# GRU gate matmuls in split float32r: hi/lo copies of weights, state and message, with the gate pipeline re-staged around them

A Trainium2 kernel in raw Bass, reviewed for correctness before it was run.

## The reference

~~~python
import numpy as np
import jax
import jax.numpy as jnp
def _softmax(x, axis=-1):
    return jax.nn.softmax(x, axis=axis)
def _gelu(x):
    return jax.nn.gelu(x, approximate=True)
def _silu(x):
    return jax.nn.silu(x)
def _sigmoid(x):
    return jax.nn.sigmoid(x)
def _layernorm(x, axis=-1, eps=1e-05):
    m = jnp.mean(x, axis=axis, keepdims=True)
    v = jnp.var(x, axis=axis, keepdims=True)
    return (x - m) / jnp.sqrt(v + eps)
def _scatter_add(tgt, idx, src, axis=0):
    return tgt.at[idx].add(src)
def _segment_sum(src, seg, n):
    return jax.ops.segment_sum(src, seg, n)
kernel_name = 'mk_adj_resnorm_d2_adj_r2_b7542e'
def setup_inputs(seed: int=0):
    np.random.seed(seed)
    _w = jnp.asarray
    def _rec_inputs():
        import jax
        import jax.numpy as jnp
        _gk = jax.random.key(seed)
        x = -0.000929 + 1 * jax.random.normal(jax.random.fold_in(_gk, 1), (8192, 128), jnp.float32)
        _w = (1.0 + jnp.arange(8192, dtype=jnp.float32)) ** (-0.5)
        _w = _w / _w.mean()
        _pij = jnp.clip(0.000488281 * _w[:, None] * _w[None, :], 0.0, 1.0)
        _a = jax.random.uniform(jax.random.fold_in(_gk, 2), (8192, 8192)) < _pij
        _a = jnp.logical_or(_a, jnp.eye(8192, dtype=bool))
        _af = _a.astype(jnp.float32)
        _af = _af * jax.random.uniform(jax.random.fold_in(_gk, 3), (8192, 8192), jnp.float32, 0.05, 1)
        adj = _af
        return (x, adj)
    x, adj = _rec_inputs()
    def _L0_gnn_setup():
        import jax, jax.numpy as jnp
        import numpy as np
        EPS = 1e-06
        key = jax.random.key(seed)
        k1, k2, k3 = jax.random.split(key, 3)
        N, F_IN, F_OUT = (4096, 128, 128)
        x = jax.random.normal(k1, (N, F_IN), dtype=jnp.float32)
        adj = jax.random.uniform(k2, (N, N), dtype=jnp.float32)
        stdv = 1.0 / np.sqrt(F_OUT)
        weight = jax.random.uniform(k3, (F_IN, F_OUT), dtype=jnp.float32, minval=-stdv, maxval=stdv)
        return {'x': x, 'adj': adj, 'weight': weight}
    _L0_gnn_all = _L0_gnn_setup()
    _L0_gnn_in = {k: v for k, v in _L0_gnn_all.items() if k in ('weight',)}
    del _L0_gnn_all
    def _L1_gnn_setup():
        import jax, jax.numpy as jnp
        import numpy as np
        N, DIM = (8192, 128)
        def _gru_cell(x, h, W_ih, W_hh, b_ih, b_hh):
            gi = x @ W_ih.T + b_ih
            gh = h @ W_hh.T + b_hh
            i_r, i_z, i_n = jnp.split(gi, 3, axis=-1)
            h_r, h_z, h_n = jnp.split(gh, 3, axis=-1)
            r = jax.nn.sigmoid(i_r + h_r)
            z = jax.nn.sigmoid(i_z + h_z)
            n = jnp.tanh(i_n + r * h_n)
            return (1.0 - z) * n + z * h
        key = jax.random.key(seed)
        ks = jax.random.split(key, 8)
        states = jax.random.normal(ks[0], (N, DIM), dtype=jnp.float32)
        adj = jax.random.uniform(ks[1], (N, N), dtype=jnp.float32)
        s = 1.0 / np.sqrt(DIM)
        W_msg = jax.random.uniform(ks[2], (DIM, DIM), minval=-s, maxval=s, dtype=jnp.float32)
        b_msg = jax.random.uniform(ks[3], (DIM,), minval=-s, maxval=s, dtype=jnp.float32)
        W_ih = jax.random.uniform(ks[4], (3 * DIM, DIM), minval=-s, maxval=s, dtype=jnp.float32)
        W_hh = jax.random.uniform(ks[5], (3 * DIM, DIM), minval=-s, maxval=s, dtype=jnp.float32)
        b_ih = jax.random.uniform(ks[6], (3 * DIM,), minval=-s, maxval=s, dtype=jnp.float32)
        b_hh = jax.random.uniform(ks[7], (3 * DIM,), minval=-s, maxval=s, dtype=jnp.float32)
        return {'states': states, 'adj': adj, 'W_msg': W_msg, 'b_msg': b_msg, 'W_ih': W_ih, 'W_hh': W_hh, 'b_ih': b_ih, 'b_hh': b_hh}
    _L1_gnn_all = _L1_gnn_setup()
    _L1_gnn_in = {k: v for k, v in _L1_gnn_all.items() if k in ('W_msg', 'b_msg', 'W_ih', 'W_hh', 'b_ih', 'b_hh')}
    del _L1_gnn_all
    return {'x': x, 'adj': adj, 'L0_gnn_weight': _L0_gnn_in['weight'], 'L1_gnn_W_msg': _L1_gnn_in['W_msg'], 'L1_gnn_b_msg': _L1_gnn_in['b_msg'], 'L1_gnn_W_ih': _L1_gnn_in['W_ih'], 'L1_gnn_W_hh': _L1_gnn_in['W_hh'], 'L1_gnn_b_ih': _L1_gnn_in['b_ih'], 'L1_gnn_b_hh': _L1_gnn_in['b_hh']}
def reference(x, adj, L0_gnn_weight, L1_gnn_W_msg, L1_gnn_b_msg, L1_gnn_W_ih, L1_gnn_W_hh, L1_gnn_b_ih, L1_gnn_b_hh):
    import jax
    import jax.numpy as jnp
    def _L0_gnn_ref(x, adj, weight):
        import jax, jax.numpy as jnp
        import numpy as np
        EPS = 1e-06
        N = adj.shape[0]
        a_tilde = adj + jnp.eye(N, dtype=adj.dtype)
        d_inv_sqrt = jax.lax.rsqrt(jnp.sum(adj, axis=1) + EPS)
        adj_norm = d_inv_sqrt[:, None] * a_tilde * d_inv_sqrt[None, :]
        support = x @ weight
        return adj_norm @ support
    def _L1_gnn_ref(states, adj, W_msg, b_msg, W_ih, W_hh, b_ih, b_hh):
        import jax, jax.numpy as jnp
        import numpy as np
        N, DIM = (8192, 128)
        def _gru_cell(x, h, W_ih, W_hh, b_ih, b_hh):
            gi = x @ W_ih.T + b_ih
            gh = h @ W_hh.T + b_hh
            i_r, i_z, i_n = jnp.split(gi, 3, axis=-1)
            h_r, h_z, h_n = jnp.split(gh, 3, axis=-1)
            r = jax.nn.sigmoid(i_r + h_r)
            z = jax.nn.sigmoid(i_z + h_z)
            n = jnp.tanh(i_n + r * h_n)
            return (1.0 - z) * n + z * h
        agg = adj @ states
        msg = jax.nn.relu(agg @ W_msg.T + b_msg)
        return _gru_cell(msg, states, W_ih, W_hh, b_ih, b_hh)
    x = _layernorm(x + _L0_gnn_ref(x, adj, L0_gnn_weight), axis=-1)
    x = _layernorm(x + _L1_gnn_ref(x, adj, L1_gnn_W_msg, L1_gnn_b_msg, L1_gnn_W_ih, L1_gnn_W_hh, L1_gnn_b_ih, L1_gnn_b_hh), axis=-1)
    return x
_drawn_inputs = setup_inputs
def setup_inputs(seed=0):
    import zlib
    import numpy as np
    out = dict(_drawn_inputs(seed))
    spreads = {}
    factors = {'L1_gnn_b_msg': 8.0, 'L1_gnn_b_ih': 3.22, 'L1_gnn_b_hh': 5.087}
    for name, (base, spread) in spreads.items():
        noise = np.random.default_rng([zlib.crc32(name.encode()), seed]).standard_normal(out[name].shape)
        drawn = base * np.exp(spread * noise) if base else spread * noise
        out[name] = jnp.asarray(drawn.astype(out[name].dtype))
    for name, factor in factors.items():
        out[name] = (out[name] * factor).astype(out[name].dtype)
    return out
~~~

## The kernel before

This version passed the check below.

Parts that the change does not touch are left out, as marked.

~~~python
import concourse.bass as bass
from concourse import mybir
from contextlib import ExitStack
def gnn_resnorm_kernel(nc, adj_blocks, x_t, x, w0, wmsg_t, b_msg, wih_t, whh_t, b_ih, b_hh, out):
    f32, f32r = mybir.dt.float32, mybir.dt.float32r
    ALU, ACT = mybir.AluOpType, mybir.ActivationFunctionType
    D = 128
    N = x.shape[0]
    W = 512
    NT = N // W
    KC = W // 128
    LN_EPS, DEG_EPS = 1e-5, 1e-6
    NP, NU, WP = N // 1024, 32, 1024
    BAND = (0, 2)
    LATE = 3
    def kept_unit(P, j):
        return j // 4 == P or (P in BAND and j // 4 == P + 1)
    def early_unit(P, j):
        return j // 4 < P or kept_unit(P, j)
    def early(i, k):
        return early_unit(i // 2, 2 * k)
    def stage_products(P):
# ... lines 23 to 52 left out
    LANDS, REUSE = 0.93, 0.6
    SUM, SUM_LOW, SUM_FIRST, FOLD, ADD = 0.92, 1.0, 0.8, 0.5, 0.52
    PRODUCT, SELF, DEGREES, SUPPORT, FEATURE, EVICT, MARGIN = 1.38, 0.72, 0.68, 0.72, 1.9, 0.56, 0.8
# ... lines 56 to 71 left out
    while at_pe < len(pe_work) or at_sum < NT1:
# ... lines 73 to 87 left out
        if at_pe < len(pe_work):
            kind, of = pe_work[at_pe]
            if kind == "product":
                g = group_of[of]
                needs = [landed.get(at1[of])] + [left.get(g - 2)] * (g >= 2 and groups[g][1][0] == of)
            else:
                needs = [{"support": xt_there, "degrees": folded, "features": featured}[kind].get(of)]
            if None not in needs:
                ready.append((max([now["pe"]] + needs), 2, kind, of))
        if to_fold is not None:
            ready.append((now["dve"], -1, "fold", to_fold))
        elif at_sum in landed:
# ... lines 100 to 115 left out
        elif kind == "product":
            now["pe"] = multiplied[of] = begin + PRODUCT + (SELF if of[1] == 4 * of[0] else 0)
            g = group_of[of]
            if groups[g][1][-1] == of:
                if g < NP:
                    left[g] = now["pe"] + EVICT
                else:
                    ended_groups[g] = now["pe"] + MARGIN
        elif kind == "degrees":
# ... lines 125 to 130 left out
        elif kind == "sum":
            P = stage_of[of]
            now["dve"] = begin + (SUM_FIRST if of == own_first[P] else SUM if T1[of][0] == P else
                                  SUM / 2 if T1[of][1] == 0 else SUM_LOW)
            summed[of] = now["dve"]
            at_sum += 1
            if row_ends[T1[of][0]] == of:
                to_fold = T1[of][0]
        elif kind == "fold":
            now["dve"] = folded[of] = begin + FOLD
            to_fold = None
        else:
            now["dve"] = left[of] = begin + ADD
            add_after[of] = at_sum - 1
# ... lines 145 to 154 left out
    whole = [i for i in range(NT) if all(early(i, k) for k in range(NT))]
    rows2 = [i for i in range(NT - 1, -1, -1) if i not in whole]
    rows3 = [15, 0, 14, 1, 13, 2, 12, 3, 11, 4, 10, 5, 9, 6, 8, 7]
    T2 = [(i, k) for i in rows2 for k in range(NT - 1, -1, -1) if not early(i, k)]
    N2 = len(T2)
    end2 = {i: max(n for n, t in enumerate(T2) if t[0] == i) for i in rows2}
    start2 = {i: min(n for n, t in enumerate(T2) if t[0] == i) for i in rows2}
    T2 += [(i, k) for i in rows3 for k in range(NT - 1, -1, -1) if early(i, k)]
    NN = len(T2)
    end3 = {i: max(n for n in range(N2, NN) if T2[n][0] == i) for i in rows3}
    start3 = {i: min(n for n in range(N2, NN) if T2[n][0] == i) for i in rows3}
    gru_at, g = {}, -100
    for i in rows3:
        g = max(end3[i], g + 9)
        gru_at[i] = g
    TAIL = gru_at[rows3[-1]] + 17 - NN
    norm_rows = whole[::-1] + rows2
    norm_no = {i: q for q, i in enumerate(norm_rows)}
    gru_no = {i: q for q, i in enumerate(rows3)}
    def normed_row(n, d):
        return next((i for i in rows2 if end2[i] + d == n), None)
    def gru_row(n, d):
        return next((i for i in rows3 if gru_at[i] + d == n), None)
    RING2, RING3 = [0, 1, 2, 3], [0, 1, 2, 3, 15, 16]
    slot_of2, before2, loads2 = [], [], []
    held2, count2 = {}, {s: count.get(s, 0) for s in RING3}
    for n in range(NN):
        if n < N2:
            s = RING2[n % 4]
        else:
            first = (N2 % 4)
            order = [(first + j) % 4 for j in range(4)] + [15, 16]
            s = order[(n - N2) % 6]
        slot_of2.append(s)
        before2.append(held2.get(s))
# ... lines 190 to 192 left out
    NHI = 3
    x_rows = x.rearrange("(t p) f -> p t f", p=128)
    out_rows = out.rearrange("(t p) f -> p t f", p=128)
    ctx = ExitStack()
    with ctx:
        def sb(name, shape, dt=f32, at=ctx):
            return at.enter_context(nc.sbuf_tensor(name, shape, dt))
        def sem(name):
            return ctx.enter_context(nc.semaphore(name))
        part = sb("part", [128, N])
        with ExitStack() as s:
            kept = sb("kept", [128, 8, KC * W], at=s)
        x1s = sb("x1s", [128, N // 128, 2, D], f32r)
        with ExitStack() as s:
            pool3 = sb("pool3", [128, 3, KC * W], at=s)
        hi = sb("hi", [128, NHI, KC, W], f32r)
        with ExitStack() as s:
            feat0 = sb("feat0", [128, N // 128, D], at=s)
        tall = sb("tall", [128, W])
        xin = sb("xin", [128, 2, KC, D])
        with ExitStack() as s:
            more = sb("more", [128, 2, KC * W], at=s)
        more_lo = sb("more_lo", [128, 2, KC, W], f32r)
        x1t = sb("x1t", [128, 2, W])
        msgt = sb("msgt", [128, W])
        gr = sb("gr", [128, W])
        gz = sb("gz", [128, W])
        with ExitStack() as s:
            ring = sb("ring", [128, 4, KC * W], at=s)
        lo = sb("lo", [128, 4, KC, W], f32r)
        with ExitStack() as s:
            colsum = sb("colsum", [128, 2, WP], at=s)
            xt = sb("xt", [128, WP], at=s)
        with ExitStack() as s:
            f0 = sb("f0", [128, 2, KC, 2, D], f32r, at=s)
        gn = sb("gn", [128, W])
        newt = sb("newt", [128, W])
        sb("gap", [128, 4, W])
        y = sb("y", [128, 2, KC, D])
        csum = y[:, :, :, :].rearrange("p a c d -> p (a c d)")
        def row_sums(R):
            return feat0[:, R * WP // 128:(R + 1) * WP // 128, :].rearrange("p c d -> p (c d)")
        stats = sb("stats", [128, 2, KC, 6])
        mv = sb("mv", [128, 2, KC, 2])
        var = sb("var", [128, 2, KC, 1])
        rstd = sb("rstd", [128, 2, KC, 1])
        dege = sb("dege", [128, WP // 128])
        dinv = sb("dinv", [128, N // 128])
        mhalf = sb("mhalf", [128, WP // 128])
        eps_ln = sb("eps_ln", [128, KC, 1])
        ones = sb("ones", [128, 1])
        ident = sb("ident", [128, 128])
        identr = sb("identr", [128, 128], f32r)
        w0_s = sb("w0_s", [128, D])
        wmsg_s = sb("wmsg_s", [128, D])
        wih_s = sb("wih_s", [128, 3 * D])
        whh_s = sb("whh_s", [128, 3 * D])
        bmsg_s = sb("bmsg_s", [128, 1])
        bih_s = sb("bih_s", [128, 3])
        bhh_s = sb("bhh_s", [128, 3])
        brz = sb("brz", [128, 2])
        weights = [(w0_s[:, :], w0), (wmsg_s[:, :], wmsg_t), (wih_s[:, :], wih_t), (whh_s[:, :], whh_t),
                   (bmsg_s[:, :], b_msg), (bih_s[:, :], b_ih), (bhh_s[:, :], b_hh)]
        NW = len(weights)
        bank = [ctx.enter_context(nc.psum_tensor(f"bank{i}", [128, W], f32)) for i in range(8)]
        p_supp, p_deg = (bank[4], bank[5]), bank[7]
        acc0, acc1, tr = (bank[0], bank[7]), (bank[6], bank[1]), (bank[4], bank[5])
        p_x, p_rows, p_r, p_z, p_in, p_hn = bank[4], bank[5], bank[0], bank[7], bank[2], bank[3]
        def slot(s):
            if s < 4:
                return ring[:, s]
            if s < 12:
                return kept[:, s - 4]
            if s < 15:
                return pool3[:, s - 12]
            return more[:, s - 15]
        def raw(s):
            return slot(s).rearrange("p (c r) -> p c r", c=KC)
        def unit(s):
            return slot(s).rearrange("p (u r) -> p u r", u=2)
        def group_bank(g, h):
            return bank[(g + len(groups)) % 2 * 2 + h]
        def low(n):
            s = slot_of2[n]
            return lo[:, s] if s < 4 else more_lo[:, s - 15]
        slot_in = [sem(f"slot_in{s}") for s in range(17)]
        xt_in = sem("xt_in")
        xin_in = [sem(f"xin_in{s}") for s in range(2)]
        stored = [sem(f"stored{s}") for s in range(2)]
        weights_in = sem("weights_in")
        consts, zeroed = sem("consts"), sem("zeroed")
        fold_done, added, brz_ready = sem("fold_done"), sem("added"), sem("brz_ready")
        sum_done, csum_ready, deg_done, deg_ready, dinv_ready = (
            sem("sum_done"), sem("csum_ready"), sem("deg_done"), sem("deg_ready"), sem("dinv_ready"))
        supp_done, feat0_ready, prod_done, evicted, half_done, last_added = (
            sem("supp_done"), sem("feat0_ready"), sem("prod_done"), sem("evicted"), sem("half_done"),
            sem("last_added"))
        hi_ready, lo_ready, tile_done = sem("hi_ready"), sem("lo_ready"), sem("tile_done")
        first_done, tall_ready, turned = sem("first_done"), sem("tall_ready"), sem("turned")
        y_ready, stats_ready, var_ready, veps_ready, rstd_ready = (
            sem("y_ready"), sem("stats_ready"), sem("var_ready"), sem("veps_ready"), sem("rstd_ready"))
        x1_ready, x1_hi_ready, x1_whole, spilled = (
            sem("x1_ready"), sem("x1_hi_ready"), sem("x1_whole"), sem("spilled"))
        agg_ready, x1t_done, x1t_ready = sem("agg_ready"), sem("x1t_done"), sem("x1t_ready")
        msg_done, msg_ready, gates_done, rz_ready = (
            sem("msg_done"), sem("msg_ready"), sem("gates_done"), sem("rz_ready"))
        nmul_done, npre_ready, n_ready = sem("nmul_done"), sem("npre_ready"), sem("n_ready")
        diff_done, new_ready, rows_done = sem("diff_done"), sem("new_ready"), sem("rows_done")
        out_ready = sem("out_ready")
        def group_left(eng, g):
            if g < NP:
                eng.wait_ge(evicted, g + 1)
            else:
                eng.wait_ge(added, g + 1 - NP)
        block = ctx.enter_context(nc.Block())
        @block.sync
        def _(sp):
            def load(s, i, k):
                P, Q, rows = i // 2, k // 2, (i % 2) * W
                for h in range(2):
                    src = adj_blocks[P * 8 + (P - Q) % 8, 2 * (k % 2) + h, :, :, rows:rows + W]
# ... lines 314 to 322 left out
            for n, (P, j) in enumerate(T1):
                if before1[n] is not None:
                    slot_free1(before1[n])
                s = slot_of1[n]
# ... lines 327 to 329 left out
            for n, (i, k) in enumerate(T2):
                s = slot_of2[n]
                if before2[n] is not None:
                    sp.wait_ge(tile_done, before2[n] + 1)
                elif s in held:
                    slot_free1(held[s])
                else:
                    sp.wait_ge(lo_ready, N2)
                load(s, i, k)
        @block.tensor
        def _(pe):
            def support(P):
# ... lines 342 to 344 left out
                for c in range(WP // 128):
                    mm = pe.matmul(p_supp[c // KC][:, (c % KC) * D:(c % KC + 1) * D], xt[:, c * 128:(c + 1) * 128],
                                   w0_s[:, :], start=True, stop=True)
                mm.then_inc(supp_done, 1)
            def degrees(P):
# ... lines 350 to 352 left out
                for b in range(WP // 128):
                    mm = pe.matmul(p_deg[:, b:b + 1], csum[:, b * 128:(b + 1) * 128], ones[:, :], start=True, stop=True)
                mm.then_inc(deg_done, 1)
            def product(P, j):
# ... lines 357 to 363 left out
                for u in range(2):
                    for h in range(2):
                        mm = pe.matmul(group_bank(g, h)[:, :], feat0[:, j * 2 + u, :],
                                       unit(slot_of1[n])[:, u, h * W:(h + 1) * W],
                                       start=begins and u == 0 and j != 4 * P,
                                       stop=ends and u == 1, skip_group_check=True)
                mm.then_inc(prod_done, 1)
            def add_self(P, g, begins):
                for c in range(WP // 128):
                    pe.matmul(group_bank(g, c // KC)[:, c % KC * 128:(c % KC + 1) * 128],
                              feat0[:, P * WP // 128 + c, :], ident[:, :],
                              start=begins and c % KC == 0, stop=False, skip_group_check=True)
            pe.wait_ge(consts, 2)
            pe.wait_ge(zeroed, 3)
            pe.wait_ge(weights_in, NW * 16)
            support(0)
            def half_product(P, j, h):
# ... lines 381 to 383 left out
                for u in range(2):
                    mm = pe.matmul(group_bank(g, h)[:, :], feat0[:, j * 2 + u, :],
                                   unit(slot_of1[n])[:, u, h * W:(h + 1) * W], start=False,
                                   stop=j == 4 * P + 3 and u == 1, skip_group_check=True)
                if h == 0:
                    mm.then_inc(prod_done, 1)
# ... lines 390 to 402 left out
            last = NP - 1
            add_self(last, group_of[(last, 4 * last)], False)
            for R, j in burst[last]:
                half_product(R, j, 1)
            for R, j in burst[last][:2]:
                half_product(R, j, 0)
            def layer(n, stationary, acc, start, stop):
                for c in range(KC):
                    fh, fl = stationary(c)
                    ah, al = hi[:, n % NHI, c, :], low(n)[:, c, :]
                    pe.matmul(acc[:, :], fh, ah, start=start and c == 0, stop=False, skip_group_check=True)
                    pe.matmul(acc[:, :], fh, al, start=False, stop=False, skip_group_check=True)
                    mm = pe.matmul(acc[:, :], fl, ah, start=False, stop=stop and c == KC - 1, skip_group_check=True)
                return mm
            def layer0(n):
                i, k = T2[n]
# ... lines 419 to 428 left out
            def layer1(n):
                i, k = T2[n]
                if n >= N2:
                    j = len(rows2) + rows3.index(i)
                    begin, stop = n == start3[i], n == end3[i]
                    pe.wait_ge(lo_ready, n + 1)
                else:
                    j = rows2.index(i)
                    begin, stop = n == start2[i], n == end2[i]
# ... lines 438 to 441 left out
                if begin and j >= len(rows2) + 2:
                    pe.wait_ge(agg_ready, j - len(rows2) - 1)
                pe.wait_ge(x1_whole, norm_no[k] + 1)
                layer(n, lambda c: (x1s[:, k * KC + c, 0, :], x1s[:, k * KC + c, 1, :]), acc1[j % 2],
                      begin, stop).then_inc(tile_done, 1)
            def turn(i):
                q = norm_no[i]
                if i in whole:
                    pe.wait_ge(last_added, q + 1)
                else:
                    pe.wait_ge(tall_ready, rows2.index(i) + 1)
                if q >= 2:
                    pe.wait_ge(y_ready, q - 1)
                for c in range(KC):
                    of = part[:, i * W + c * 128:i * W + (c + 1) * 128] if i in whole else tall[:, c * 128:(c + 1) * 128]
                    mm = pe.transpose(tr[q % 2][:, c * D:(c + 1) * D], of, ident[:, :])
                mm.then_inc(turned, 1)
            def x1t_step(i):
                g = gru_no[i]
                if g == 0:
                    pe.wait_ge(y_ready, NT)
                else:
                    pe.wait_ge(msg_ready, g)
                for c in range(KC):
                    pe.matmul(p_x[:, c * 128:(c + 1) * 128], x1s[:, i * KC + c, 0, :], identr[:, :], start=True, stop=False,
                              skip_group_check=True)
                    mm = pe.matmul(p_x[:, c * 128:(c + 1) * 128], x1s[:, i * KC + c, 1, :], identr[:, :], start=False,
                                   stop=True, skip_group_check=True)
                mm.then_inc(x1t_done, 1)
            def msg_step(i):
                g = gru_no[i]
                pe.wait_ge(agg_ready, g + 1)
                pe.wait_ge(x1t_ready, g + 1)
                pe.matmul(p_x[:, :], wmsg_s[:, :], tall[:, :], start=True, stop=True).then_inc(msg_done, 1)
                h = x1t[:, g % 2, :]
                if g:
                    pe.wait_ge(npre_ready, g)
                pe.matmul(p_r[:, :], whh_s[:, 0:D], h, start=True, stop=False)
                pe.matmul(p_z[:, :], whh_s[:, D:2 * D], h, start=True, stop=False)
                pe.matmul(p_hn[:, :], whh_s[:, 2 * D:3 * D], h, start=True, stop=True)
            def gates_step(i):
                g = gru_no[i]
                pe.wait_ge(msg_ready, g + 1)
                pe.matmul(p_r[:, :], wih_s[:, 0:D], msgt[:, :], start=False, stop=True)
                pe.matmul(p_z[:, :], wih_s[:, D:2 * D], msgt[:, :], start=False, stop=True)
                pe.matmul(p_in[:, :], wih_s[:, 2 * D:3 * D], msgt[:, :], start=True, stop=True).then_inc(gates_done, 1)
            def rows_step(i):
                g = gru_no[i]
                pe.wait_ge(new_ready, g + 1)
                if g:
                    pe.wait_ge(out_ready, g)
                for c in range(KC):
                    mm = pe.transpose(p_rows[:, c * D:(c + 1) * D], newt[:, c * 128:(c + 1) * 128], ident[:, :])
                mm.then_inc(rows_done, 1)
            turn(whole[1])
            for R, j in burst[last][2:]:
                half_product(R, j, 0)
            layer0(0)
            turn(whole[0])
            layer0(1)
            layer1(0)
            for n in range(1, NN + TAIL):
                if 2 <= n < N2:
                    layer0(n)
                i = normed_row(n, 1)
                if i is not None:
                    turn(i)
                if n < NN:
                    layer1(n)
                i = gru_row(n, 1)
                if i is not None:
                    x1t_step(i)
                i = gru_row(n, 3)
                if i is not None:
                    msg_step(i)
                i = gru_row(n, 5)
                if i is not None:
                    gates_step(i)
                i = gru_row(n, 11)
                if i is not None:
                    rows_step(i)
        @block.scalar
        def _(act):
            for dst, src in weights:
                act.dma_start(dst, src).then_inc(weights_in, 16)
            def feature(P):
                t0 = P * WP // 128
                act.wait_ge(deg_done, P + 1)
                act.activation(dege[:, :], p_deg[:, 0:WP // 128], ACT.Copy, bias=DEG_EPS).then_inc(deg_ready, 1)
                act.wait_ge(supp_done, P + 1)
                act.wait_ge(dinv_ready, P + 1)
                for c in range(WP // 128):
                    ins = act.activation(feat0[:, t0 + c, :], p_supp[c // KC][:, (c % KC) * D:(c % KC + 1) * D], ACT.Copy,
                                         scale=dinv[:, t0 + c:t0 + c + 1])
                ins.then_inc(feat0_ready, 1)
            def evict(g):
                R, units = groups[g]
                act.wait_ge(prod_done, product_no[units[-1]])
                for h in range(2):
                    i = 2 * R + h
                    ins = act.activation(part[:, i * W:(i + 1) * W], group_bank(g, h)[:, :], ACT.Copy)
                ins.then_inc(evicted, 1)
            def hi_tile(n):
                act.wait_ge(slot_in[slot_of2[n]], loads2[n] * 16)
                if n < NHI:
                    act.wait_ge(sum_done, held[12 + n] + 1)
                    if early_unit(*T1[held[12 + n]]):
                        act.wait_ge(prod_done, product_no[T1[held[12 + n]]])
                else:
                    act.wait_ge(tile_done, n - NHI + 1)
                ins = act.activation(hi[:, n % NHI], raw(slot_of2[n]), ACT.Copy)
                if n >= N2:
                    ins.then_inc(hi_ready, 1)
            def hi_f0(n):
                i, k = T2[n]
                if n < N2:
                    if n == 0:
                        act.wait_ge(feat0_ready, NP)
                    if n >= 2:
                        act.wait_ge(first_done, n - 1)
                    act.activation(f0[:, n % 2, :, 0, :], feat0[:, k * KC:(k + 1) * KC, :], ACT.Copy)\
                        .then_inc(hi_ready, 1)
            def x1_hi(i):
                q = norm_no[i]
                act.wait_ge(x1_ready, q + 1)
                act.activation(x1s[:, i * KC:(i + 1) * KC, 0, :], y[:, q % 2], ACT.Copy).then_inc(x1_hi_ready, 1)
            def spill(i):
                j = rows2.index(i)
                act.wait_ge(tile_done, end2[i] + 1)
                act.wait_ge(tall_ready, j + 1)
                act.activation(part[:, i * W:(i + 1) * W], acc1[j % 2][:, :], ACT.Copy).then_inc(spilled, 1)
            def x1t_step(i):
                g = gru_no[i]
                act.wait_ge(x1t_done, g + 1)
                if g >= 2:
                    act.wait_ge(new_ready, g - 1)
                act.activation(x1t[:, g % 2, :], p_x[:, :], ACT.Copy).then_inc(x1t_ready, 1)
            def msg_step(i):
                act.wait_ge(msg_done, gru_no[i] + 1)
                act.activation(msgt[:, :], p_x[:, :], ACT.Relu, bias=bmsg_s[:, 0:1]).then_inc(msg_ready, 1)
            def rz_step(i):
                act.wait_ge(brz_ready, 1)
                act.wait_ge(gates_done, gru_no[i] + 1)
                act.activation(gr[:, :], p_r[:, :], ACT.Sigmoid, bias=brz[:, 0:1])
                act.activation(gz[:, :], p_z[:, :], ACT.Sigmoid, bias=brz[:, 1:2], scale=-1.0).then_inc(rz_ready, 1)
            def n_step(i):
                act.wait_ge(npre_ready, gru_no[i] + 1)
                act.activation(gn[:, :], gn[:, :], ACT.Tanh, bias=bih_s[:, 2:3]).then_inc(n_ready, 1)
            for P in range(NP):
                feature(P)
                for g in {0: range(0, NP - 1), 1: [NP - 1]}.get(P, []):
                    evict(g)
            for n in range(2):
                hi_tile(n)
                hi_f0(n)
            hi_tile(2)
            x1_hi(whole[1])
            hi_f0(2)
            x1_hi(whole[0])
            for n in range(3, NN + TAIL):
                if n < NN:
                    hi_tile(n)
                    hi_f0(n)
                i = normed_row(n, 3)
                if i is not None:
                    spill(i)
                i = normed_row(n, 5)
                if i is not None:
                    x1_hi(i)
                i = gru_row(n, 5)
                if i is not None:
                    x1t_step(i)
                i = gru_row(n, 6)
                if i is not None:
                    msg_step(i)
                i = gru_row(n, 9)
                if i is not None:
                    rz_step(i)
                i = gru_row(n, 11)
                if i is not None:
                    n_step(i)
        @block.vector
        def _(dve):
            dve.memset(ones[:, :], 1.0).then_inc(zeroed, 1)
            dve.memset(mhalf[:, :], -0.5).then_inc(zeroed, 1)
            dve.memset(eps_ln[:, :, :], LN_EPS).then_inc(zeroed, 1)
            dve.wait_ge(consts, 2)
            dve.tensor_copy(identr[:, :], ident[:, :])
            def flat(tile):
                return tile.rearrange("p c r -> p (c r)")
            cs = flat(colsum[:, :, :])
            folds = 0
# ... lines 634 to 642 left out
            for P in range(NP):
                own = [t for t in stage_units(P) if t[0] == P]
                for R, j in stage_units(P):
# ... lines 646 to 650 left out
                    if (R, j) == own[0]:
                        if P:
                            dve.wait_ge(csum_ready, P)
                        if P < 2:
                            dve.tensor_copy(cs, slot(slot_of1[n])).then_inc(sum_done, 1)
                        else:
                            dve.tensor_tensor(colsum[:, 0, :], row_sums(P), of[:, 0, :], ALU.add)
                            dve.tensor_copy(colsum[:, 1, :], of[:, 1, :]).then_inc(sum_done, 1)
                    elif R == P:
                        dve.tensor_tensor(cs, cs, slot(slot_of1[n]), ALU.add).then_inc(sum_done, 1)
                    elif j == 0:
                        dve.tensor_tensor(row_sums(R), of[:, 0, :], of[:, 1, :], ALU.add).then_inc(sum_done, 1)
                    else:
                        dve.tensor_tensor(row_sums(R), row_sums(R), of[:, 0, :], ALU.add).then_inc(fold_done, 1)
                        folds += 1
# ... lines 666 to 672 left out
                    for g in range(NP, len(groups) - 1):
                        if add_after[g] == n and n < NT1 - 1:
                            add_group(g)
            dve.wait_ge(weights_in, NW * 16)
            dve.tensor_tensor(brz[:, 0:1], bih_s[:, 0:1], bhh_s[:, 0:1], ALU.add)
            dve.scalar_tensor_tensor(brz[:, 1:2], bih_s[:, 1:2], -1.0, bhh_s[:, 1:2], ALU.mult, ALU.subtract)\
               .then_inc(brz_ready, 1)
            def split_lo(n):
                i, k = T2[n]
                dve.wait_ge(hi_ready, n + 1)
                ins = dve.tensor_tensor(flat(low(n)), flat(raw(slot_of2[n])), flat(hi[:, n % NHI]).bitcast(f32),
                                        ALU.subtract)
                if n < N2:
                    ins = dve.tensor_tensor(f0[:, n % 2, :, 1, :], feat0[:, k * KC:(k + 1) * KC, :],
                                            f0[:, n % 2, :, 0, :].bitcast(f32), ALU.subtract)
                ins.then_inc(lo_ready, 1)
            def norm_stats(at, src):
                for c in range(KC):
                    ins = dve.bn_stats(stats[:, at % 2, c, :], src(c))
                ins.then_inc(stats_ready, 1)
                dve.wait_ge(stats_ready, at + 1)
                for c in range(KC):
                    ins = dve.bn_aggr(mv[:, at % 2, c, :], stats[:, at % 2, c, :])
                ins.then_inc(var_ready, 1)
            def normalize(at, src, dst):
                dve.wait_ge(rstd_ready, at + 1)
                for c in range(KC):
                    ins = dve.tensor_scalar(dst(c), src(c), mv[:, at % 2, c, 0:1], rstd[:, at % 2, c, :],
                                            ALU.subtract, ALU.mult)
                return ins
            def tall_step(i):
                j = rows2.index(i)
# ... lines 705 to 723 left out
            def x1_lo(i):
                q = norm_no[i]
                dve.wait_ge(x1_hi_ready, q + 1)
                dve.tensor_tensor(x1s[:, i * KC:(i + 1) * KC, 1, :], y[:, q % 2],
                                  x1s[:, i * KC:(i + 1) * KC, 0, :].bitcast(f32), ALU.subtract).then_inc(x1_whole, 1)
            def agg_step(i):
                g = gru_no[i]
                acc = acc1[(len(rows2) + g) % 2]
                dve.wait_ge(tile_done, end3[i] + 1)
                if g:
                    dve.wait_ge(msg_done, g)
                if i in whole:
                    ins = dve.tensor_copy(tall[:, :], acc[:, :])
                else:
                    dve.wait_ge(spilled, rows2.index(i) + 1)
                    ins = dve.tensor_tensor(tall[:, :], part[:, i * W:(i + 1) * W], acc[:, :], ALU.add)
                ins.then_inc(agg_ready, 1)
            def npre_step(i):
                g = gru_no[i]
                dve.wait_ge(rz_ready, g + 1)
                if g:
                    dve.wait_ge(diff_done, 2 * g)
                dve.scalar_tensor_tensor(gn[:, :], p_hn[:, :], bhh_s[:, 2:3], gr[:, :], ALU.add, ALU.mult)\
                   .then_inc(nmul_done, 1)
                dve.wait_ge(nmul_done, g + 1)
                dve.tensor_tensor(gn[:, :], gn[:, :], p_in[:, :], ALU.add).then_inc(npre_ready, 1)
            def new_step(i):
                g = gru_no[i]
                h = x1t[:, g % 2, :]
                dve.wait_ge(n_ready, g + 1)
                if g:
                    dve.wait_ge(rows_done, g)
                dve.tensor_tensor(newt[:, :], h, gn[:, :], ALU.subtract).then_inc(diff_done, 1)
                dve.wait_ge(diff_done, 2 * g + 1)
                dve.tensor_tensor(newt[:, :], newt[:, :], gz[:, :], ALU.mult).then_inc(diff_done, 1)
                dve.wait_ge(diff_done, 2 * g + 2)
                dve.scalar_tensor_tensor(newt[:, :], h, 2.0, newt[:, :], ALU.mult, ALU.subtract).then_inc(new_ready, 1)
            def out_stats(i):
                g = gru_no[i]
                dve.wait_ge(rows_done, g + 1)
                norm_stats(NT + g, lambda c: p_rows[:, c * D:(c + 1) * D])
            def out_step(i):
                g = gru_no[i]
                if g >= 2:
                    dve.wait_ge(stored[g % 2], (g // 2) * 16)
                normalize(NT + g, lambda c: p_rows[:, c * D:(c + 1) * D], lambda c: y[:, g % 2, c, :])\
                    .then_inc(out_ready, 1)
            def add_half(h):
                g = len(groups) - 1
                if h == 1:
                    dve.wait_ge(half_done, 1)
                else:
                    dve.wait_ge(prod_done, len(products))
                rows = part[:, (2 * groups[g][0] + h) * W:(2 * groups[g][0] + h + 1) * W]
# ... lines 778 to 791 left out
            for n in range(2, NN + TAIL):
                if n < NN:
                    split_lo(n)
                i = normed_row(n, 2)
                if i is not None:
                    tall_step(i)
                i = normed_row(n, 3)
                if i is not None:
                    row_step(i)
                i = normed_row(n, 4)
                if i is not None:
                    x1_step(i)
                i = normed_row(n, 5)
                if i is not None:
                    x1_lo(i)
                i = gru_row(n, 3)
                if i is not None:
                    agg_step(i)
                i = gru_row(n, 9)
                if i is not None:
                    npre_step(i)
                i = gru_row(n, 11)
                if i is not None:
                    new_step(i)
                i = gru_row(n, 14)
                if i is not None:
                    out_stats(i)
                i = gru_row(n, 16)
                if i is not None:
                    out_step(i)
        @block.gpsimd
        def _(pool):
            pool.memset(ident[:, :], 0.0).then_inc(consts, 1)
            pool.wait_ge(consts, 1)
# ... lines 826 to 832 left out
            def load_rows(q):
                i = norm_rows[q]
                if q < 2:
                    pool.wait_ge(prod_done, product_no[(NP - 1, 5)])
                else:
                    pool.wait_ge(y_ready, q - 1)
                pool.dma_start(xin[:, q % 2], x_rows[:, i * KC:(i + 1) * KC, :]).then_inc(xin_in[q % 2], 16)
            def deviation(at):
                pool.wait_ge(var_ready, at + 1)
                pool.tensor_tensor(var[:, at % 2], mv[:, at % 2, :, 1:2], eps_ln[:, :, :], ALU.add).then_inc(veps_ready, 1)
                pool.wait_ge(veps_ready, at + 1)
                pool.tensor_tensor(rstd[:, at % 2], var[:, at % 2], mhalf[:, 0:KC].rearrange("p (c o) -> p c o", o=1), ALU.pow)\
                    .then_inc(rstd_ready, 1)
            load_rows(0)
# ... lines 847 to 857 left out
def kernel(x, adj, L0_gnn_weight, L1_gnn_W_msg, L1_gnn_b_msg, L1_gnn_W_ih, L1_gnn_W_hh, L1_gnn_b_ih, L1_gnn_b_hh):
    import numpy as np
    import concourse.bacc as bacc
    from concourse.bass_utils import run_bass_kernel_spmd
    W, NP, D = 1024, 8, 128
# ... lines 863 to 879 left out
    }
    nc = bacc.Bacc("TRN2", target_bir_lowering=False, num_devices=1)
    aps = {n: nc.dram_tensor(n, v.shape, mybir.dt.from_np(v.dtype), kind="ExternalInput").ap()
           for n, v in arrays.items()}
    out = nc.dram_tensor("out", (NP * W, D), mybir.dt.float32, kind="ExternalOutput").ap()
    gnn_resnorm_kernel(nc, **aps, out=out)
    return run_bass_kernel_spmd(nc, [arrays], core_ids=[0]).results[0]["out"]
~~~

## The change

The six gate products of the GRU ran as plain fp32 matmuls. The change runs each as three float32r matmuls (hi·hi, hi·lo, lo·hi), the same scheme `layer` uses for the adjacency products, so accuracy stays near fp32 while TensorE does cheaper passes. ScalarE writes the rounded hi halves and VectorE subtracts to get the lo halves. To fit SBUF, `x1t` becomes single-buffered and `x1th` takes the half it frees, the lo halves of message and weights overwrite their fp32 sources, and the other new tiles use the old `gap`. The gate steps move by a tile or two to make room for the splits.

~~~diff
--- before.py
+++ after.py
@@ -212,10 +212,13 @@
         xin = sb("xin", [128, 2, KC, D])
         with ExitStack() as s:
             more = sb("more", [128, 2, KC * W], at=s)
         more_lo = sb("more_lo", [128, 2, KC, W], f32r)
-        x1t = sb("x1t", [128, 2, W])
-        msgt = sb("msgt", [128, W])
+        x1t = sb("x1t", [128, W])
+        x1th = sb("x1th", [128, W], f32r)
+        with ExitStack() as s:
+            msgt = sb("msgt", [128, W], at=s)
+        msgl = sb("msgl", [128, W], f32r)
         gr = sb("gr", [128, W])
         gz = sb("gz", [128, W])
         with ExitStack() as s:
             ring = sb("ring", [128, 4, KC * W], at=s)
@@ -226,9 +229,13 @@
         with ExitStack() as s:
             f0 = sb("f0", [128, 2, KC, 2, D], f32r, at=s)
         gn = sb("gn", [128, W])
         newt = sb("newt", [128, W])
-        sb("gap", [128, 4, W])
+        x1tl = sb("x1tl", [128, W], f32r)
+        msgh = sb("msgh", [128, W], f32r)
+        wihh_s = sb("wihh_s", [128, 3 * D], f32r)
+        whhh_s = sb("whhh_s", [128, 3 * D], f32r)
+        sb("gap", [128, 2 * D])
         y = sb("y", [128, 2, KC, D])
         csum = y[:, :, :, :].rearrange("p a c d -> p (a c d)")
         def row_sums(R):
             return feat0[:, R * WP // 128:(R + 1) * WP // 128, :].rearrange("p c d -> p (c d)")
@@ -244,10 +251,14 @@
         ident = sb("ident", [128, 128])
         identr = sb("identr", [128, 128], f32r)
         w0_s = sb("w0_s", [128, D])
         wmsg_s = sb("wmsg_s", [128, D])
-        wih_s = sb("wih_s", [128, 3 * D])
-        whh_s = sb("whh_s", [128, 3 * D])
+        with ExitStack() as s:
+            wih_s = sb("wih_s", [128, 3 * D], at=s)
+        wihl_s = sb("wihl_s", [128, 3 * D], f32r)
+        with ExitStack() as s:
+            whh_s = sb("whh_s", [128, 3 * D], at=s)
+        whhl_s = sb("whhl_s", [128, 3 * D], f32r)
         bmsg_s = sb("bmsg_s", [128, 1])
         bih_s = sb("bih_s", [128, 3])
         bhh_s = sb("bhh_s", [128, 3])
         brz = sb("brz", [128, 2])
@@ -292,11 +303,13 @@
         y_ready, stats_ready, var_ready, veps_ready, rstd_ready = (
             sem("y_ready"), sem("stats_ready"), sem("var_ready"), sem("veps_ready"), sem("rstd_ready"))
         x1_ready, x1_hi_ready, x1_whole, spilled = (
             sem("x1_ready"), sem("x1_hi_ready"), sem("x1_whole"), sem("spilled"))
-        agg_ready, x1t_done, x1t_ready = sem("agg_ready"), sem("x1t_done"), sem("x1t_ready")
-        msg_done, msg_ready, gates_done, rz_ready = (
-            sem("msg_done"), sem("msg_ready"), sem("gates_done"), sem("rz_ready"))
+        agg_ready, x1t_done, x1t_ready, x1t_split = (
+            sem("agg_ready"), sem("x1t_done"), sem("x1t_ready"), sem("x1t_split"))
+        w_hi_ready, w_split, h_done = sem("w_hi_ready"), sem("w_split"), sem("h_done")
+        msg_done, msg_ready, msg_split, gates_done, rz_ready = (
+            sem("msg_done"), sem("msg_ready"), sem("msg_split"), sem("gates_done"), sem("rz_ready"))
         nmul_done, npre_ready, n_ready = sem("nmul_done"), sem("npre_ready"), sem("n_ready")
         diff_done, new_ready, rows_done = sem("diff_done"), sem("new_ready"), sem("rows_done")
         out_ready = sem("out_ready")
         def group_left(eng, g):
@@ -460,9 +473,9 @@
                 g = gru_no[i]
                 if g == 0:
                     pe.wait_ge(y_ready, NT)
                 else:
-                    pe.wait_ge(msg_ready, g)
+                    pe.wait_ge(msg_ready, 2 * g)
                 for c in range(KC):
                     pe.matmul(p_x[:, c * 128:(c + 1) * 128], x1s[:, i * KC + c, 0, :], identr[:, :], start=True, stop=False,
                               skip_group_check=True)
                     mm = pe.matmul(p_x[:, c * 128:(c + 1) * 128], x1s[:, i * KC + c, 1, :], identr[:, :], start=False,
@@ -472,20 +485,29 @@
                 g = gru_no[i]
                 pe.wait_ge(agg_ready, g + 1)
                 pe.wait_ge(x1t_ready, g + 1)
                 pe.matmul(p_x[:, :], wmsg_s[:, :], tall[:, :], start=True, stop=True).then_inc(msg_done, 1)
-                h = x1t[:, g % 2, :]
+            def gate(acc, wh, wl, q, xh, xl, start, stop):
+                cols = slice(q * D, (q + 1) * D)
+                pe.matmul(acc[:, :], wh[:, cols], xh, start=start, stop=False, skip_group_check=True)
+                pe.matmul(acc[:, :], wh[:, cols], xl, start=False, stop=False, skip_group_check=True)
+                return pe.matmul(acc[:, :], wl[:, cols], xh, start=False, stop=stop, skip_group_check=True)
+            def h_step(i):
+                g = gru_no[i]
+                pe.wait_ge(x1t_split, g + 1)
                 if g:
                     pe.wait_ge(npre_ready, g)
-                pe.matmul(p_r[:, :], whh_s[:, 0:D], h, start=True, stop=False)
-                pe.matmul(p_z[:, :], whh_s[:, D:2 * D], h, start=True, stop=False)
-                pe.matmul(p_hn[:, :], whh_s[:, 2 * D:3 * D], h, start=True, stop=True)
+                else:
+                    pe.wait_ge(w_split, 1)
+                gate(p_r, whhh_s, whhl_s, 0, x1th[:, :], x1tl[:, :], True, False)
+                gate(p_z, whhh_s, whhl_s, 1, x1th[:, :], x1tl[:, :], True, False)
+                gate(p_hn, whhh_s, whhl_s, 2, x1th[:, :], x1tl[:, :], True, True).then_inc(h_done, 1)
             def gates_step(i):
                 g = gru_no[i]
-                pe.wait_ge(msg_ready, g + 1)
-                pe.matmul(p_r[:, :], wih_s[:, 0:D], msgt[:, :], start=False, stop=True)
-                pe.matmul(p_z[:, :], wih_s[:, D:2 * D], msgt[:, :], start=False, stop=True)
-                pe.matmul(p_in[:, :], wih_s[:, 2 * D:3 * D], msgt[:, :], start=True, stop=True).then_inc(gates_done, 1)
+                pe.wait_ge(msg_split, g + 1)
+                gate(p_r, wihh_s, wihl_s, 0, msgh[:, :], msgl[:, :], False, True)
+                gate(p_z, wihh_s, wihl_s, 1, msgh[:, :], msgl[:, :], False, True)
+                gate(p_in, wihh_s, wihl_s, 2, msgh[:, :], msgl[:, :], True, True).then_inc(gates_done, 1)
             def rows_step(i):
                 g = gru_no[i]
                 pe.wait_ge(new_ready, g + 1)
                 if g:
@@ -510,12 +532,15 @@
                     layer1(n)
                 i = gru_row(n, 1)
                 if i is not None:
                     x1t_step(i)
-                i = gru_row(n, 3)
+                i = gru_row(n, 4)
                 if i is not None:
                     msg_step(i)
                 i = gru_row(n, 5)
+                if i is not None:
+                    h_step(i)
+                i = gru_row(n, 6)
                 if i is not None:
                     gates_step(i)
                 i = gru_row(n, 11)
                 if i is not None:
@@ -569,17 +594,27 @@
                 j = rows2.index(i)
                 act.wait_ge(tile_done, end2[i] + 1)
                 act.wait_ge(tall_ready, j + 1)
                 act.activation(part[:, i * W:(i + 1) * W], acc1[j % 2][:, :], ACT.Copy).then_inc(spilled, 1)
+            def split_weights():
+                act.wait_ge(weights_in, NW * 16)
+                act.activation(wihh_s[:, :], wih_s[:, :], ACT.Copy)
+                act.activation(whhh_s[:, :], whh_s[:, :], ACT.Copy).then_inc(w_hi_ready, 1)
             def x1t_step(i):
                 g = gru_no[i]
                 act.wait_ge(x1t_done, g + 1)
-                if g >= 2:
-                    act.wait_ge(new_ready, g - 1)
-                act.activation(x1t[:, g % 2, :], p_x[:, :], ACT.Copy).then_inc(x1t_ready, 1)
+                if g:
+                    act.wait_ge(new_ready, g)
+                    act.wait_ge(h_done, g)
+                act.activation(x1t[:, :], p_x[:, :], ACT.Copy)
+                act.activation(x1th[:, :], p_x[:, :], ACT.Copy).then_inc(x1t_ready, 1)
             def msg_step(i):
-                act.wait_ge(msg_done, gru_no[i] + 1)
+                g = gru_no[i]
+                act.wait_ge(msg_done, g + 1)
+                if g:
+                    act.wait_ge(gates_done, g)
                 act.activation(msgt[:, :], p_x[:, :], ACT.Relu, bias=bmsg_s[:, 0:1]).then_inc(msg_ready, 1)
+                act.activation(msgh[:, :], p_x[:, :], ACT.Relu, bias=bmsg_s[:, 0:1]).then_inc(msg_ready, 1)
             def rz_step(i):
                 act.wait_ge(brz_ready, 1)
                 act.wait_ge(gates_done, gru_no[i] + 1)
                 act.activation(gr[:, :], p_r[:, :], ACT.Sigmoid, bias=brz[:, 0:1])
@@ -607,12 +642,14 @@
                     spill(i)
                 i = normed_row(n, 5)
                 if i is not None:
                     x1_hi(i)
+                if n == N2 // 4:
+                    split_weights()
                 i = gru_row(n, 5)
                 if i is not None:
                     x1t_step(i)
-                i = gru_row(n, 6)
+                i = gru_row(n, 7)
                 if i is not None:
                     msg_step(i)
                 i = gru_row(n, 9)
                 if i is not None:
@@ -737,8 +774,20 @@
                 else:
                     dve.wait_ge(spilled, rows2.index(i) + 1)
                     ins = dve.tensor_tensor(tall[:, :], part[:, i * W:(i + 1) * W], acc[:, :], ALU.add)
                 ins.then_inc(agg_ready, 1)
+            def split_weights():
+                dve.wait_ge(w_hi_ready, 1)
+                dve.tensor_tensor(wihl_s[:, :], wih_s[:, :], wihh_s[:, :].bitcast(f32), ALU.subtract)
+                dve.tensor_tensor(whhl_s[:, :], whh_s[:, :], whhh_s[:, :].bitcast(f32), ALU.subtract).then_inc(w_split, 1)
+            def x1t_lo(i):
+                g = gru_no[i]
+                dve.wait_ge(x1t_ready, g + 1)
+                dve.tensor_tensor(x1tl[:, :], x1t[:, :], x1th[:, :].bitcast(f32), ALU.subtract).then_inc(x1t_split, 1)
+            def msg_lo(i):
+                g = gru_no[i]
+                dve.wait_ge(msg_ready, 2 * g + 2)
+                dve.tensor_tensor(msgl[:, :], msgt[:, :], msgh[:, :].bitcast(f32), ALU.subtract).then_inc(msg_split, 1)
             def npre_step(i):
                 g = gru_no[i]
                 dve.wait_ge(rz_ready, g + 1)
                 if g:
@@ -748,9 +797,9 @@
                 dve.wait_ge(nmul_done, g + 1)
                 dve.tensor_tensor(gn[:, :], gn[:, :], p_in[:, :], ALU.add).then_inc(npre_ready, 1)
             def new_step(i):
                 g = gru_no[i]
-                h = x1t[:, g % 2, :]
+                h = x1t[:, :]
                 dve.wait_ge(n_ready, g + 1)
                 if g:
                     dve.wait_ge(rows_done, g)
                 dve.tensor_tensor(newt[:, :], h, gn[:, :], ALU.subtract).then_inc(diff_done, 1)
@@ -806,8 +855,16 @@
                     x1_lo(i)
                 i = gru_row(n, 3)
                 if i is not None:
                     agg_step(i)
+                if n == N2 // 4:
+                    split_weights()
+                i = gru_row(n, 5)
+                if i is not None:
+                    x1t_lo(i)
+                i = gru_row(n, 7)
+                if i is not None:
+                    msg_lo(i)
                 i = gru_row(n, 9)
                 if i is not None:
                     npre_step(i)
                 i = gru_row(n, 11)
~~~

## The check

The check is the build for the chip, then a run in the instruction-level simulator with its race detector on. The run must end, and the outputs must be finite and agree with the reference within bounds. The ways it can end:

A. it passes
B. a data race: two accesses to the same memory (SBUF, PSUM or DRAM) that nothing orders, a PSUM bank conflict among them
C. a semaphore race: a wait that different increments can meet, or an increment or clear that is not ordered with a wait and can change what the wait sees
D. deadlock or hang: instructions wait on each other for ever, whether the build finds the cycle, the simulator stops, or the run times out
E. NaN or inf turns up in an output or on the way
F. wrong values: finite, but they differ from the reference by more than the check allows
G. a read of memory that was never written or still holds another tile's data, or an access out of bounds
H. the build refuses the kernel: no space, an operand or instruction that the hardware rules do not allow, or a check of the builder such as low-precision accumulation
I. the chip stops the program with an error

## The review, before the run

**Layout.**
- The `feat0` overlay held `x1t` 4096 + `msgt` 2048 bytes. It now holds `x1t` 2048, `x1th` 2048 and `msgt`/`msgl` 2048, so `gr`, `gz` and `ring` do not move.
- The `colsum`+`xt` overlay is 12288 bytes. `gn`, `newt`, `x1tl`, `msgh` take 4×2048, `wihh_s`, `whhh_s` 2×1536, gap 1024: 12288, so `y` stays put.
- `f0` is 8192 bytes and ends where `wihh_s` begins. The weight halves written at n = 26, while `f0` is live, overlay only `xt`. Its last reader is `support(7)`, and ScalarE has passed `act.wait_ge(supp_done, P + 1)` for P = 7.
- `x1tl` and `msgh` overlay `f0`. Their first writes follow `x1t_done` and `msg_done`, which PE issues after every `layer0`.

**Weights.** ScalarE waits `weights_in` and writes both hi tiles. VectorE waits `w_hi_ready` before overwriting `wih_s`/`whh_s` in place. PE waits `w_split` at g = 0. Both loops reach n = N2//4 = 26 exactly once.

**x1t, now one buffer (least trusted place).** ScalarE's write for row g waits `new_ready, g` (last VectorE read of row g-1) and `h_done, g` (PE reads of `x1th`/`x1tl`). `h_done` also implies `x1t_split`, so `x1t_lo` has finished. VectorE writes `x1tl` after `x1t_ready, g + 1`, which follows that `h_done` wait.

**Message.** `msgt`/`msgh` are rewritten after `gates_done, g`. `msg_lo` overwrites `msgt` only after `msg_ready, 2 * g + 2`, so both Relu passes are done. PE reuses `p_x` after `msg_ready, 2 * g`, matching two increments per row. The shown waits were all updated. The omitted sections precede the GRU or handle loads and stores, and are unlikely to wait on it.

**PSUM.**
- `p_r`/`p_z` open in `h_step` and close in `gates_step`; only other banks (`acc1` on 6 and 1) are written between.
- Each gate sets `start` only on its first matmul, so no partial sum is cleared.
- `h_step` waits `npre_ready, g`, which covers ScalarE's reads of `p_r`/`p_z` and VectorE's of `p_hn`/`p_in`.
- `p_x` is rewritten by `msg_step` after `x1t_ready`, incremented on the second copy.

**Deadlock.** N2 = 104, NN = 256, and GRU rows start at least 9 tiles apart. With row base G:
- PE at G+4 waits for ScalarE at G+5, whose `hi_tile(G+5)` needs only `layer1(G+2)`.
- PE `h_step` at G+5 waits for `x1t_lo` at VectorE G+5, which needs the same ScalarE step.
- PE `gates_step` at G+6 waits for `msg_lo` at VectorE G+7. That needs `hi_tile(G+7)`, hence `layer1(G+4)`, plus `msg_done` from G+4. Both are already issued.
- ScalarE's tighter `new_ready, g` wait at G+5 needs the previous row's `new_step`, at VectorE G+2 when spacing is 9. That needs `n_step` at ScalarE G+2 and an older `rows_done`.
- `rows_step` at G+11 needs the previous `out_step`, at VectorE G+7 or earlier.
- TAIL = 17 reaches n = 272 = 256+16, covering the last row's `out_step`.

No cycle found.

**WAR on gr and gz.** PE's previous `rows_step` waited `new_ready` before this row's gates, and ScalarE now waits it directly. `npre_ready` covers `gr`.

**Build and dtype.** Each new float32r matmul pairs two float32r operands, written as float32r by ScalarE or VectorE. In-place float32r output over an fp32 tile is already done by `lo` over `ring`. The SBUF total is unchanged. Five more semaphores bring the total to about 73 of the 256 on the core that the Trainium skill's overview gives, of which some are reserved.

**Numerics.** Only lo·lo is dropped, as in the already passing `layer`. Column groups 0, 1, 2 still feed r, z, n. `new_step` still uses the full fp32 `x1t`. Every byte of the new tiles is written before its first read.

Chances: A 0.88, B 0.04, C 0.01, D 0.02, E 0.005, F 0.015, G 0.01, H 0.015, I 0.005.
Forecast: A.

## The result

The version passed the check. It also gave the right result on a Trainium2 chip.

## Why

The version passed and gave the right result on a Trainium2 chip. No earlier try and no run with a part left out is shown, so each slip named below is a reading of the code, not run.

**One `x1t` instead of two.** In row g, ScalarE writes `x1t` and `x1th` only after `act.wait_ge(new_ready, g)`. The last increment that meets it comes from the previous row's final `scalar_tensor_tensor`, the last reader of `x1t`. The same wait covers PE's reads of `x1th` and `x1tl`. `new_step` waits for `n_ready`, which depends through `npre_ready` and `rz_ready` on `gates_done`, and PE increments that after `h_step`. ScalarE's own earlier `rz_step` also waited for `gates_done`. So `act.wait_ge(h_done, g)`, and `act.wait_ge(gates_done, g)` in `msg_step`, repeat an order that already exists. The wait that carries the change is `new_ready`. Left at the old `g - 1`, it would have let ScalarE overwrite `x1t` while the previous `new_step` still read it (not run).

**`msg_ready` counts two per row.** Both Relu passes increment it, and both waits on it count two per row: `pe.wait_ge(msg_ready, 2 * g)` and `dve.wait_ge(msg_ready, 2 * g + 2)`. The PE wait repeats an order that already exists: PE's own earlier `gates_step` waited for `msg_split`, which follows both passes of the previous row. The VectorE wait is the one that counts. `msg_lo` needs both passes, since it reads `msgh` as well as `msgt`.

**In-place lo halves.** `msgl` replaces `msgt`, `wihl_s` replaces `wih_s` and `whhl_s` replaces `whh_s`, each at the same address and element by element. ScalarE's reads of the fp32 weights end before `w_hi_ready`, and PE reads the halves only after `w_split`. No shown line reads the fp32 weights later.

**Overlays.** `gn`, `newt`, `x1tl` and `msgh` take 4 × 2048 = 8192 bytes, exactly `f0`. The two weight halves and the gap take 1536 + 1536 + 1024 = 4096 bytes, exactly `xt`. The weights are split at n = 104 // 4 = 26, while `f0` is still live. They touch only `xt`, whose last `support` ScalarE waited for in `feature`. `x1tl` and `msgh` are first written after `x1t_done` and `msg_done`, which PE issues after every `layer0`. Placed over the `f0` bytes, the weight halves would have collided with tiles still in use.

**No cycle.** While tiles remain, ScalarE at iteration m + 3 needs `tile_done` of m + 1, that is `layer1(m)`. PE issues `layer1(m)` before its GRU steps of iteration m. So, as far as `tile_done` goes, a PE step may wait for work up to three iterations ahead on ScalarE or VectorE. The leads of the steps that the change moved or added are:
- `msg_step` at G+4 waits for ScalarE at G+5: one.
- `h_step` at G+5 waits for VectorE at G+5: zero.
- `gates_step` at G+6 waits for VectorE at G+7: one.

Rows are at least 9 iterations apart, so the previous `new_step` falls at G+2 or earlier, before ScalarE's `x1t_step` at G+5. A lead of four would have stalled PE behind its own unissued `layer1` (not run).

**PSUM and numbers.** `start` is true only on the first matmul of each `gate` group, and `gates_step` passes `False` for `p_r` and `p_z`. A `start` on their input half would have dropped the hidden-state half. Each lo tile is fp32 minus the value actually stored as hi, so lo·lo is the only product left out; the lo tiles are themselves stored as float32r. `new_step` still reads the fp32 `x1t`.

The evidence does not settle how far the error changed, nor whether the kernel became faster. The omitted lines are vouched for only by the pass.

## On a chip

A simulator pass alone leaves open whether the chip rounds float32r operands as the simulator does, and what the change does to the run time. The reported right result on Trainium2 shows that, for that run, any difference in rounding did not spoil the result, and nothing shown measures the second. That PSUM sharing is kept apart by semaphores rests on the code; that an overlap would raise an error on the chip rests on the PSUM page of the Trainium skill.

## The review in hindsight

The forecast was right. Two steps decided it. One named the single-buffered `x1t` as least trusted and closed it with "`new_ready, g` (last VectorE read of row g-1)". The other checked that `msg_lo` waits for `msg_ready, 2 * g + 2`, "so both Relu passes are done". The byte counts of both overlays and the per-row schedule also hold when recomputed: 104 tiles in pass two, 256 in all, and a last `out_step` at 272.

Two things were left unsaid. The review credits `h_done, g` with protecting PE's reads, although `new_ready, g` already implies them through `gates_done`. It therefore did not separate the wait that matters from the redundant ones. The deadlock section lists leads correctly but gives no limit for them. `tile_done` with `NHI` = 3 sets that limit at three iterations. Neither point alters the verdict.

## What to carry to other kernels

When a double buffer becomes single, find the last reader of the previous trip and check that the writer's wait in trip g, on a semaphore that counts one per trip, moved from the count `g - 1` to the count `g`. When a semaphore gains a second increment per trip, rescale every wait on it. When steps of a software pipeline move, work out how many iterations ahead one engine may wait for another before the wait depends on its own later work. For tiles placed over freed memory, compare byte ranges with what is live at the first write, as the weight halves over `xt` and not `f0` show here.
